# A change to a kernel

A Trainium2 kernel in raw Bass. Each change is traced through the code before it is run; then its result is given, and at the end why.

## The inputs

From the reference program:

~~~python
kernel_name = 'mk_cond_seq_d2_seqx_r4_2fb039'
~~~

The reference program's inputs, by name, type and shape:

~~~text
x: float32 [32, 256, 256]
cond_1024: float32 [32, 256]
L0_cond_norm1_w: float32 [256]
L0_cond_film1_w: float32 [256, 512]
L0_cond_film1_b: float32 [512]
L0_cond_q_w: float32 [256, 256]
L0_cond_q_b: float32 [256]
L0_cond_k_w: float32 [256, 256]
L0_cond_k_b: float32 [256]
L0_cond_v_w: float32 [256, 256]
L0_cond_v_b: float32 [256]
L0_cond_proj_w: float32 [256, 256]
L0_cond_proj_b: float32 [256]
L0_cond_norm2_w: float32 [256]
L0_cond_film2_w: float32 [256, 512]
L0_cond_film2_b: float32 [512]
L0_cond_mlp_w1: float32 [256, 1024]
L0_cond_mlp_b1: float32 [1024]
L0_cond_mlp_w2: float32 [1024, 256]
L0_cond_mlp_b2: float32 [256]
L1_cond_w_ada: float32 [256, 1536]
L1_cond_b_ada: float32 [1536]
L1_cond_w_qkv: float32 [256, 768]
L1_cond_w_proj: float32 [256, 256]
L1_cond_b_proj: float32 [256]
L1_cond_w_mlp1: float32 [256, 1024]
L1_cond_b_mlp1: float32 [1024]
L1_cond_w_mlp2: float32 [1024, 256]
L1_cond_b_mlp2: float32 [256]
~~~

## The kernel

This version passes the check below. Parts that the changes do not touch are left out, as marked.

~~~python
from contextlib import ExitStack
import concourse.bass as bass
from concourse import mybir
from concourse.alu_op_type import AluOpType as ALU
F32 = mybir.dt.float32
F32R = mybir.dt.float32r
ACT = mybir.ActivationFunctionType
AX = mybir.AxisListType.X
P = 128
EPS = 1e-6
UNROLL = 2
PEEL = 4
class Seq:
    def __init__(self, reg, off):
        self.reg, self.off = reg, off
    def back(self, n):
        return Seq(self.reg, self.off - n)
# ... lines 18 to 26 left out
    def before_first(self):
        return self.reg is None and self.off < 0
    def exists(self, n):
        return self.reg is not None or 0 <= self.off < n
class Event:
    def __init__(self, sem, per, base=0):
        self.sem, self.per, self.base = sem, per, base
    def by(self, instruction):
        instruction.then_inc(self.sem, 1)
    def wait(self, eng, seq, k=None):
        k = self.per if k is None else k
        if seq.reg is not None or seq.off * self.per + k > 0:
            eng.wait_ge(self.sem, seq.num * self.per + self.base + k)
# ... lines 40 to 47 left out
def build(nc, a, out, mod_dram):
    NB, S, D = a["x"].shape
    TH, KT = S // P, D // P
    HID = a["L0_cond_mlp_w1"].shape[1]
    HT = HID // P
    NH, CH = 16, D // 16
    assert TH == 2 and KT == 2 and HT == 8 and NB % UNROLL == 0
    root, semaphores, events = ExitStack(), ExitStack(), {}
    def allocator(stack, prefix):
        def sb(name, shape, dt=F32):
            return stack.enter_context(nc.sbuf_tensor(prefix + name, shape, dt))
        def ps(name, shape, dt=F32):
            return stack.enter_context(nc.psum_tensor(prefix + name, shape, dt))
        def sem(name):
            return semaphores.enter_context(nc.semaphore(prefix + name))
        def event(name, per=1):
# ... lines 64 to 67 left out
            else:
                events[name] = Event(semaphores.enter_context(nc.semaphore("e_" + name)), per)
            return events[name]
        return sb, ps, sem, event
    with semaphores, root:
        sb, ps, sem, event = allocator(root, "")
# ... lines 74 to 80 left out
        scale1a, shift1a = sb("scale1a", [P, KT * NB]), sb("shift1a", [P, KT * NB])
        scale1m, shift1m = sb("scale1m", [P, KT * NB]), sb("shift1m", [P, KT * NB])
        gates = sb("gates", [NB, 2 * D])
        def x_at(seq):
            return xv[:, seq.pair, seq.par]
# ... lines 86 to 88 left out
        def mm3(eng, out_ap, pairs, start=True, stop=True, skip=False):
# ... lines 90 to 129 left out
                def _(eng):
                    eng.memset(neghalf[:, :], -0.5)
                    eng.memset(ident[:, :], 0.0).then_inc(s_id, 1)
                    eng.wait_ge(s_id, 1)
                    eng.affine_select(out=ident[:, :], in_=ident[:, :], compare_op=ALU.not_equal, fill=1.0,
                                      base=0, pattern=[[-1, P]], channel_multiplier=1).then_inc(s_id, 1)
# ... lines 136 to 212 left out
                self.xhat = sb("xhat", [P, TH * D])
# ... lines 214 to 242 left out
            def root(self, eng, b):
                self.e_var.wait(eng, b)
                self.e_xhat.wait(eng, b.back(1))
                self.e_rstd.by(eng.tensor_tensor(self.rstd[:, :], self.var[:, :], neghalf[:, :], ALU.pow))
# ... lines 247 to 282 left out
            def tokens(self, b, t, h=None):
                c = slice(t * S, (t + 1) * S) if h is None else slice(t * S + h * P, t * S + (h + 1) * P)
                return self.hi[b.par][:, c], self.lo[b.par][:, c]
        def hold_weights(sb, specs):
            return {key: (sb("wt_" + key + "_hi", [P, v.shape[0] // P * v.shape[1]], F32R),
                          sb("wt_" + key + "_lo", [P, v.shape[0] // P * v.shape[1]], F32R), v) for key, v in specs}
# ... lines 289 to 310 left out
        def weight(w, k, c0, n):
            _, hi, lo, t, N, *_ = w
            return hi[:, k * N + c0:k * N + c0 + n], lo[:, k * N + c0:k * N + c0 + n]
# ... lines 314 to 344 left out
                        def _(eng):
                            emit_hi(eng, ws)
                            eng.wait_ge(s_cp, 3)
                            eng.activation(vp_hi[:, :], w_vp[:, :], ACT.Copy).then_inc(s_cp, 1)
# ... lines 349 to 395 left out
                qk = {n: sb(n, [P, KT * S], F32R) for n in ("q_hi", "q_lo", "k_hi", "k_lo")}
# ... lines 397 to 571 left out
                        def it(i):
                            f = i.back(1)
                            if f.exists(NB):
                                e_xb.wait(eng, f.back(UNROLL))
                                eng.dma_start(orow_bc[f.par][:, :], rd[f.pair, f.par, 0:D].partition_broadcast(P))\
                                   .then_inc(s_row[f.par], 16)
                        run_pipeline(eng, NB, 3, it)
        def phase_mlp(layer):
            l1 = layer == 1
            with ExitStack() as st:
# ... lines 582 to 609 left out
                        def _(eng):
                            emit_hi(eng, ws)
                        @blk.tensor
                        def _(eng):
                            for t in range(HT):
                                ins = shift_bias(eng, hbank[0], t * NB, ws["w1"], t * P, shift1m if l1 else shift0m)
                            ins.then_inc(s_mm, 1)
# ... lines 617 to 633 left out
                tmp = sb("tmp", [P, TH * D]) if l1 else None
# ... lines 635 to 641 left out
                with nc.Block() as blk:
# ... lines 643 to 692 left out
                        def it(i):
                            f, m = i, i.back(1)
                            for u in range(3):
                                gelu(m, u)
                            if f.exists(NB):
                                norm.evac_hi(eng, f)
                            gelu(m, 3)
                        run_pipeline(eng, NB, 2, it)
                    @blk.vector
                    def _(eng):
# ... lines 703 to 710 left out
                        def it(i):
# ... lines 712 to 715 left out
                            if r.exists(NB):
# ... lines 717 to 720 left out
                                if l1:
                                    e_res.wait(eng, r.back(1))
                                    t3 = tmp[:, :].rearrange("p (h n) -> p h n", h=TH)
# ... lines 724 to 739 left out
                    def _(eng):
                        def it(i):
# ... lines 742 to 744 left out
                            if m.exists(NB):
                                e_res.wait(eng, m.back(UNROLL))
                                if l1:
                                    eng.wait_ge(s_gin[m.par], (m.pair + 1) * 16)
# ... lines 749 to 753 left out
                    if l1:
                        @blk.sync
                        def _(eng):
                            gd = mod_dram[1].rearrange("(j u) n -> j u n", u=UNROLL)
                            od = out.rearrange("(j u) (h p) n -> j u p h n", u=UNROLL, p=P)
                            def it(i):
                                f, r = i, i.back(2)
                                if f.exists(NB):
                                    e_res.wait(eng, f.back(UNROLL))
                                    eng.dma_start(gbc[f.par][:, :], gd[f.pair, f.par].partition_broadcast(P))\
                                       .then_inc(s_gin[f.par], 16)
                                if r.exists(NB):
                                    e_res.wait(eng, r)
                                    eng.dma_start(od[r.pair, r.par], x_at(r)).then_inc(s_out[r.par], 16)
                            run_pipeline(eng, NB, 2, it)
                            for s in s_out:
                                eng.wait_ge(s, NB // UNROLL * 16)
        def phase_l1_attention():
            with ExitStack() as st:
                sb, ps, sem, event = allocator(st, "C_")
                sbank = banks[:2]
                stbank = banks[2:4]
                ybank, misc = banks[4], banks[5:8]
                bias_q, bias_k = sb("bias_q", [P, KT * NB]), sb("bias_k", [P, KT * NB])
# ... lines 778 to 799 stand in the diff
                            eng.dma_start(mod_dram[0], gate_row[:, :]).then_inc(s_b, 16)
                            eng.wait_ge(s_b, 32)
# ... lines 802 to 833 stand in the diff
                            eng.wait_ge(s_in, 16)
                            for k in range(KT):
                                ins = eng.matmul(misc[1][0:NB, 0:D], cv[:, k * NB:(k + 1) * NB], raw[:, k * N:(k + 1) * N],
                                                 start=k == 0, stop=k == KT - 1)
# ... lines 838 to 843 stand in the diff
                                eng.memset(seltmp[:, :], 0.0).then_inc(s_z, 1)
                                z += 1
# ... lines 846 to 852 stand in the diff
                                eng.tensor_copy(sel[name][:, :], seltmp[:, :]).then_inc(s_z, 1)
                                z += 1
                            eng.wait_ge(s_mm, 1)
                            for i, dst in enumerate((bias_q, bias_k, cv)):
# ... lines 857 to 862 stand in the diff
                            eng.tensor_tensor(brow[:, :], misc[1][0:NB, 0:D], brow[:, :], ALU.add).then_inc(s_g, 1)
                            eng.wait_ge(s_g, 2)
# ... lines 865 to 871 stand in the diff
                mhl = [sb(f"mhl{w}", [NH // 2, 2 * S], F32R) for w in range(2)]
                ysb = [sb(f"ysb{w}", [P, 2 * S]) for w in range(2)]
                yrec = sb("yrec", [P, NH])
                ytok = sb("ytok", [P, TH * D])
                y_hi, y_lo = sb("y_hi", [P, KT * S], F32R), sb("y_lo", [P, KT * S], F32R)
                xb = sb("xb", [P, TH * D])
                gbc = [sb(f"gbc{u}", [P, 2 * D]) for u in range(UNROLL)]
# ... lines 879 to 885 stand in the diff
                e_av = event("av", 4)
                e_ysb, e_y1, e_yrec, e_ytok = (event(n, 2) for n in ("ysb", "y1", "yrec", "ytok"))
                e_yhi, e_ylo = event("yhi"), event("ylo")
# ... lines 889 to 922 stand in the diff
                    def _(eng):
                        def scores(b, h):
# ... lines 925 to 932 stand in the diff
                                                 qs[b.par][:, t * S + qh * P:t * S + (qh + 1) * P],
                                                 kx[b.par][e][:, t * S:(t + 1) * S], start=True, stop=True)
                            e_s.by(ins)
                        def scores_t(b, h):
                            t, e = divmod(h, 2)
                            if h % 8 == 0:
                                eng.wait_ge(s_mdma[h // 8][b.par], (b.pair + 1) * MAX_DMAS * 16)
# ... lines 940 to 945 left out
                        def weighted_v(b, g):
                            e_exp.wait(eng, b, 4 * g + 4)
                            if g == 0:
                                e_vev.wait(eng, b)
# ... lines 950 to 960 left out
                        def max_t(b, w):
                            e_max.wait(eng, b, 8 * w + 8)
                            for qh in range(TH):
                                ins = eng.transpose(mbank(f"M{w}")[0:NH // 2, qh * P:(qh + 1) * P],
                                                    negmax[:, qh * NH + 8 * w:qh * NH + 8 * w + 8], ident[:, :])
                            e_mT.by(ins)
                        def y_tok(b, w):
# ... lines 968 to 974 left out
                        def y_chan(b):
# ... lines 976 to 980 left out
                            e_y2.by(ins)
                        def project(b):
                            e_ylo.wait(eng, b)
                            for h in range(TH):
                                ins = mm3(eng, mbank("PR")[:, h * D:(h + 1) * D], [
                                    ((y_hi[:, t * S + h * P:t * S + (h + 1) * P],
# ... lines 987 to 1104 stand in the diff
                        def maximum(b, h):
# ... lines 1106 to 1112 stand in the diff
                            e_mlo.by(eng.tensor_tensor(mhl[w][:, S:2 * S], mbank(f"M{w}")[0:NH // 2, 0:S],
                                                       mhl[w][:, 0:S].bitcast(F32), ALU.subtract))
                        def lo_bias(b, name, hi, lo, bias, e_in, e_out):
                            e_in.wait(eng, b)
                            for t in range(KT):
                                c = slice(t * S, (t + 1) * S)
# ... lines 1119 to 1128 stand in the diff
                            if w == 0:
                                e_ytok.wait(eng, b.back(1))
                            else:
                                e_ytok.wait(eng, b, 1)
                            e_yrec.by(eng.reciprocal(yrec[:, :], src[:, :, CH]))
                            e_yrec.wait(eng, b, w + 1)
                            if w == 0:
                                e_y2.wait(eng, b.back(1))
                            for q in range(TH):
                                r3 = yrec[:, q * 8:(q + 1) * 8].unsqueeze(2).broadcast_to([P, 8, CH])
# ... lines 1139 to 1192 stand in the diff
                                for h in range(TH):
# ... lines 1194 to 1223 stand in the diff
        phase_mlp(1)
def kernel(**inputs):
# ... lines 1226 to 1235 left out
    nb, _, d = aps["x"].shape
    mod_dram = nc.dram_tensor("mod_rows", [3, nb, 2 * d], F32, kind="Internal").ap()
# ... lines 1238 to 1240 left out
~~~

## The check

Each version is built for the chip and then run in the instruction-level simulator with its race detector on. The run must end, and the outputs must be finite and agree with the reference within bounds. A version can fail by a data race, a semaphore race, a deadlock, NaN or inf, wrong values, a read of memory that it has not written, or a refusal by the build. The simulator fills memory that was never written with NaN and refuses most reads of bytes that still belong to an earlier tile.

## Change 1, to the kernel above

~~~diff
--- before.py
+++ after.py
@@ -778,22 +778,30 @@
                 NT = NH // 2
                 HALF = P // 2
                 ROW_HI, ROW_LO = 3 * CH, 3 * CH + 1
-                MAX_DMAS = 4
-                sel = {n: sb("sel_" + n, [P, 4 * P], F32R) for n in ("q_hi", "q_lo", "k_hi", "k_lo")}
-                keep_half = [sb(f"keep{e}", [P, 1]) for e in range(2)]
-                one_rows = [sb(f"ones{e}", [P, 1]) for e in range(2)]
+                MAX_DMAS = 2
+                K_SLOTS = ("hi", "lo", "hi")
+                K_DMAS = 2 * len(K_SLOTS)
+                sel = {n: sb("sel_" + n, [P, 4 * P], F32R) for n in ("hi", "lo")}
+                kx = [[sb(f"kx{u}{e}", [P, NT * S], F32R) for e in range(2)] for u in range(UNROLL)]
+                wk_hi, wk_lo = sb("wk_hi", [P, KT * D], F32R), sb("wk_lo", [P, KT * D], F32R)
                 vaug = [sb(f"vaug{u}", [P, TH * NH * 32]) for u in range(UNROLL)]
-                held = hold_weights(sb, [("qkv", a["L1_cond_w_qkv"]), ("proj", a["L1_cond_w_proj"])])
+                held = hold_weights(sb, [(n, a["L1_cond_w_qkv"][:, c:c + D]) for n, c in (("q", D), ("v", 2 * D))] +
+                                    [("proj", a["L1_cond_w_proj"])])
                 with ExitStack() as pre:
                     psb, _, psem, _ = allocator(pre, "Cp_")
                     ws = load_weights(psb, psem, held)
                     cv = psb("cv", [P, KT * NB])
                     brow, gate_row = psb("brow", [NB, D]), psb("gate_row", [NB, 2 * D])
                     seltmp = psb("seltmp", [P, 4 * P])
+                    one_rows = [psb(f"ones{e}", [P, 1]) for e in range(2)]
+                    wk_raw, wk = psb("wk_raw", [P, KT * D]), psb("wk", [P, KT * D])
+                    s_wk, s_kp, s_kh = psem("wk"), psem("kp"), psem("kh")
                     s_b, s_mm, s_cv, s_pj, s_g, s_z, s_m = (psem(n) for n in ("b", "mm", "cv", "pj", "g", "z", "m"))
                     with nc.Block() as blk:
                         @blk.sync
                         def _(eng):
+                            eng.dma_start(wk_raw[:, :].rearrange("p (t n) -> p t n", t=KT),
+                                          a["L1_cond_w_qkv"][:, 0:D].rearrange("(t p) n -> p t n", p=P)).then_inc(s_wk, 16)
                             emit_loads(eng, ws)
                             eng.dma_start(brow[:, :], a["L1_cond_b_proj"].partition_broadcast(NB)).then_inc(s_b, 16)
                             eng.wait_ge(s_g, 3)
@@ -802,32 +810,40 @@
                         @blk.scalar
                         def _(eng):
                             emit_hi(eng, ws)
+                            eng.wait_ge(s_kp, 1)
+                            eng.activation(wk_hi[:, :], wk[:, :], ACT.Copy).then_inc(s_kh, 1)
+                            eng.wait_ge(s_m, 6)
+                            for u in range(UNROLL):
+                                for e in range(2):
+                                    eng.activation(kx[u][e][:, :], one_rows[e][:, 0:1].broadcast_to([P, NT * S]), ACT.Copy)
                         @blk.gpsimd
                         def _(eng):
                             for u in range(UNROLL):
                                 v4 = vaug[u][:, :].rearrange("p (k h c) -> p k h c", k=TH, c=32)
                                 eng.memset(v4[:, :, :, CH:32], 1.0)
                             for e in range(2):
-                                eng.memset(keep_half[e][:, :], 0.0).then_inc(s_m, 1)
                                 eng.memset(one_rows[e][:, :], 1.0).then_inc(s_m, 1)
-                            eng.wait_ge(s_m, 4)
-                            for e in range(2):
-                                eng.memset(keep_half[e][e * HALF:(e + 1) * HALF, :], 1.0).then_inc(s_m, 1)
-                            eng.wait_ge(s_m, 6)
+                            eng.wait_ge(s_m, 2)
                             for e in range(2):
                                 eng.affine_select(out=one_rows[e][:, :], in_=one_rows[e][:, :], compare_op=ALU.is_ge,
                                                   fill=0.0, base=-(e * HALF + ROW_HI), pattern=[[0, 1]],
                                                   channel_multiplier=1).then_inc(s_m, 1)
-                            eng.wait_ge(s_m, 8)
+                            eng.wait_ge(s_m, 4)
                             for e in range(2):
                                 eng.affine_select(out=one_rows[e][:, :], in_=one_rows[e][:, :], compare_op=ALU.is_ge,
                                                   fill=0.0, base=e * HALF + ROW_LO, pattern=[[0, 1]],
-                                                  channel_multiplier=-1)
+                                                  channel_multiplier=-1).then_inc(s_m, 1)
                         @blk.tensor
                         def _(eng):
-                            for i, c0 in enumerate((D, 0, 2 * D)):
+                            for i, n in ((0, "q"), (2, "v")):
                                 for t in range(KT):
-                                    ins = shift_bias(eng, misc[0], (i * KT + t) * NB, ws["qkv"], c0 + t * P, shift1a)
+                                    shift_bias(eng, misc[0], (i * KT + t) * NB, ws[n], t * P, shift1a)
+                            eng.wait_ge(s_kp, 1)
+                            for t in range(KT):
+                                for k in range(KT):
+                                    ins = eng.matmul(misc[0][:, (KT + t) * NB:(KT + t + 1) * NB],
+                                                     wk[:, k * D + t * P:k * D + (t + 1) * P],
+                                                     shift1a[:, k * NB:(k + 1) * NB], start=k == 0, stop=k == KT - 1)
                             ins.then_inc(s_mm, 1)
                             eng.wait_ge(s_cv, 1)
                             raw, _, _, t, N, _, s_in, _ = ws["proj"]
@@ -838,6 +854,13 @@
                             ins.then_inc(s_pj, 1)
                         @blk.vector
                         def _(eng):
+                            eng.wait_ge(s_wk, 16)
+                            for k in range(KT):
+                                for e in range(2):
+                                    d4 = wk[:, k * D + e * P:k * D + (e + 1) * P].rearrange("p (w c t) -> p w c t", w=2, c=CH)
+                                    s5 = wk_raw[:, k * D:(k + 1) * D].rearrange("p (w t e c) -> p w c t e", w=2, e=2, c=CH)
+                                    ins = eng.tensor_copy(d4, s5[:, :, :, :, e])
+                            ins.then_inc(s_kp, 1)
                             z = 0
                             for name in sel:
                                 eng.wait_ge(s_z, z)
@@ -846,7 +869,7 @@
                                 eng.wait_ge(s_z, z)
                                 d5 = seltmp[:, :].rearrange("p (u e g c) -> p u e g c", u=4, e=2, c=CH)
                                 i4 = ident[:, :].rearrange("p (u e c) -> p u e c", u=4, e=2)
-                                for slot in {"q_hi": (0, 1), "q_lo": (2,), "k_hi": (0, 2), "k_lo": (1,)}[name]:
+                                for slot in {"hi": (0, 1), "lo": (2,)}[name]:
                                     eng.tensor_copy(d5[:, :, :, slot], i4).then_inc(s_z, 1)
                                     z += 1
                                 eng.wait_ge(s_z, z)
@@ -857,6 +880,8 @@
                                 ins = eng.tensor_copy(dst[:, :], misc[0][:, i * KT * NB:(i + 1) * KT * NB])
                             ins.then_inc(s_cv, 1)
                             emit_lo(eng, ws)
+                            eng.wait_ge(s_kh, 1)
+                            eng.tensor_tensor(wk_lo[:, :], wk[:, :], wk_hi[:, :].bitcast(F32), ALU.subtract)
                             eng.wait_ge(s_pj, 1)
                             eng.wait_ge(s_b, 16)
                             eng.tensor_copy(gate_row[:, 0:D], gates[:, 0:D]).then_inc(s_g, 1)
@@ -865,7 +890,6 @@
                             eng.tensor_tensor(gate_row[:, D:2 * D], gates[:, 0:D], brow[:, :], ALU.mult).then_inc(s_g, 1)
                 qk = {n: sb(n, [P, KT * S], F32R) for n in ("q_hi", "q_lo", "k_hi", "k_lo")}
                 qs = [sb(f"qs{u}", [P, NT * S], F32R) for u in range(UNROLL)]
-                kx = [[sb(f"kx{u}{e}", [P, NT * S], F32R) for e in range(2)] for u in range(UNROLL)]
                 NP = 8
                 probs = [sb(f"probs{i}", [P, TH * S]) for i in range(NP)]
                 negmax = sb("negmax", [P, TH * NH])
@@ -879,7 +903,8 @@
                 tmp = sb("tmp", [P, TH * D])
                 e_q, e_k, e_v, e_y2, e_pr = (event(n) for n in ("q", "k", "v", "y2", "pr"))
                 e_hiq, e_hik, e_loq, e_lok, e_vev = (event(n) for n in ("hiq", "hik", "loq", "lok", "vev"))
-                e_sq, e_sk, e_sqev, e_skev0, e_skev1 = (event(n, 4) for n in ("sq", "sk", "sqev", "skev0", "skev1"))
+                e_sq, e_sqev = event("sq", 4), event("sqev", 4)
+                s_kst = [[sem(f"kst{w}{u}") for u in range(UNROLL)] for w in range(2)]
                 e_s, e_max, e_st, e_exp = (event(n, NH) for n in ("s", "max", "st", "exp"))
                 e_mT, e_mhi, e_mlo = (event(n, 2) for n in ("mT", "mhi", "mlo"))
                 s_mdma = [[sem(f"mdma{w}{u}") for u in range(UNROLL)] for w in range(2)]
@@ -889,34 +914,46 @@
                 e_xb, e_tmp, e_res = event("xb"), event("tmp"), event("res")
                 s_gin = [sem(f"gin{u}") for u in range(UNROLL)]
                 scl = 1.0 / CH
-                ORDER = [(0, "M1", 2), (2, "v", 1), (3, "Y1b", 3), (4, "T", 0), (5, "Y2", 3), (6, "q", 0),
-                         (7, "k", 0), (8, "PR", 3), (9, "M0", 1),
-                         (10, "SQ0", 0), (10, "SK0", 0), (11, "Y1a", 2), (12, "SQ1", 0), (12, "SK1", 0),
-                         (14, "SQ2", 0), (14, "SK2", 0), (15, "SQ3", 0), (15, "SK3", 0)]
-                names = [n for _, n, _ in ORDER]
-                skew = {n: k for _, n, k in ORDER}
-                assert len(ORDER) % 3 == 0
-                norm = Norm(sb, event, False, scale1a, misc[names.index("T") % 3], (e_v, 1))
+                T_PE = {"T": 0, "q": 3, "k": 6, "v": 18, "SQ0": 8, "SQ1": 10, "SQ2": 12, "SQ3": 16,
+                        "M0": 25, "M1": 33, "AV0": 37, "AV1": 41, "AV2": 46, "AV3": 49,
+                        "Y1a": 44, "Y1b": 52, "Y2": 55, "PR": 58}
+                T_ACT = {"hi_h": 1, "hi_q": 4, "hi_k": 7, "v": 19, "SQ0": 9, "SQ1": 11, "SQ2": 13, "SQ3": 17,
+                         "M0": 26, "M1": 34, "Y0": 42, "Y1": 50, "hi_y": 56}
+                T_DVE = {"stats": -4, "xhat": -2, "lo_h": 2, "lo_q": 5, "lo_k": 8, "M0": 27, "M1": 35,
+                         "Y1a": 45, "Y1b": 53, "lo_y": 57, "out": 59}
+                EARLY = 4
+                T_S, T_ST = {h: 16 + h for h in range(NH)}, {h: 32 + h for h in range(NH)}
+                def schedule(*tables):
+                    tasks = [(t + EARLY, n) for table in tables for n, t in table.items()]
+                    return [(t // NH, n) for t, n in sorted(tasks, key=lambda task: task[0] % NH)]
+                pe_order = schedule(T_S, {f"ST{h}": t for h, t in T_ST.items()}, T_PE)
+                MAX_SKEW = max(k for k, _ in pe_order)
+                def run_tasks(eng, order, work):
+                    def it(i):
+                        for k, name in order:
+                            if i.back(k).exists(NB):
+                                work(name, i.back(k))
+                    run_pipeline(eng, NB, MAX_SKEW, it)
+                ring = [(k, n) for k, n in pe_order if n in T_PE and not n.startswith("AV")]
+                names = [n for _, n in ring]
+                def mbank(name):
+                    return misc[names.index(name) % 3]
+                norm = Norm(sb, event, False, scale1a, mbank("T"), (e_v, 1))
                 freed = {"M0": (e_mlo, 1), "M1": (e_mlo, 2), "v": (e_vev, 1), "Y1a": (e_ytok, 1), "Y1b": (e_ytok, 2),
                          "T": (norm.e_lo, 1), "Y2": (e_ylo, 1), "q": (e_loq, 1), "k": (e_lok, 1), "PR": (e_tmp, 1)}
-                for u in range(4):
-                    freed[f"SQ{u}"] = (e_sqev, u + 1)
-                    freed[f"SK{u}"] = (e_skev1, u + 1)
-                def mbank(name):
-                    return misc[names.index(name) % 3]
-                def bank_free(eng, name, i):
-                    n = names.index(name)
-                    while True:
-                        n -= 3
-                        if n < 0:
-                            n += len(names)
-                            i = i.back(1)
-                        prev = i.back(skew[names[n]])
-                        if i.before_first():
-                            return
-                        if prev.exists(NB):
-                            ev, k = freed[names[n]]
-                            ev.wait(eng, prev, k)
+                freed.update({f"SQ{u}": (e_sqev, u + 1) for u in range(4)})
+                def bank_free(eng, name, b):
+                    mine = [(k, n) for k, n in ring if mbank(n) is mbank(name)]
+                    at = [n for _, n in mine].index(name)
+                    i = Seq(b.reg, b.off + mine[at][0])
+                    while not i.before_first():
+                        at -= 1
+                        if at < 0:
+                            at, i = len(mine) - 1, i.back(1)
+                        k, prev = mine[at]
+                        if i.back(k).exists(NB):
+                            ev, count = freed[prev]
+                            ev.wait(eng, i.back(k), count)
                             return
                 with nc.Block() as blk:
                     @blk.tensor
@@ -925,8 +962,8 @@
                             t, e = divmod(h, 2)
                             if h % 4 == 0:
                                 e_sqev.wait(eng, b, h // 4 + 1)
-                                e_skev0.wait(eng, b, h // 4 + 1)
-                                e_skev1.wait(eng, b, h // 4 + 1)
+                            if h % 8 == 0:
+                                eng.wait_ge(s_kst[h // 8][b.par], (b.pair + 1) * K_DMAS * 16)
                             e_max.wait(eng, b, h - 1)
                             for qh in range(TH):
                                 ins = eng.matmul(sbank[h % 2][:, qh * S:(qh + 1) * S],
@@ -987,118 +1024,101 @@
                                       y_lo[:, t * S + h * P:t * S + (h + 1) * P]),
                                      weight(ws["proj"], t, 0, D)) for t in range(KT)])
                             e_pr.by(ins)
-                        def qk_cm(b, name, c0, done):
+                        def qk_cm(b, name, w_hi, w_lo, done):
                             norm.e_lo.wait(eng, b)
                             for t in range(KT):
+                                c = [slice(k * D + t * P, k * D + (t + 1) * P) for k in range(KT)]
                                 ins = mm3(eng, mbank(name)[:, t * S:(t + 1) * S],
-                                          [(weight(ws["qkv"], k, c0 + t * P, P), norm.tokens(b, k)) for k in range(KT)])
+                                          [((w_hi[:, c[k]], w_lo[:, c[k]]), norm.tokens(b, k)) for k in range(KT)])
                             done.by(ins)
                         def v_tok(b):
                             for h in range(TH):
                                 ins = mm3(eng, mbank("v")[:, h * D:(h + 1) * D],
-                                          [(norm.tokens(b, k, h), weight(ws["qkv"], k, 2 * D, D)) for k in range(KT)])
+                                          [(norm.tokens(b, k, h), weight(ws["v"], k, 0, D)) for k in range(KT)])
                             e_v.by(ins)
-                        def stack(b, name, src, e_in, done, u):
+                        def stack(b, u):
                             if u == 0:
-                                e_in.wait(eng, b)
+                                e_loq.wait(eng, b)
                             for d in range(2):
                                 t, uu = divmod(2 * u + d, 4)
-                                for k, part in enumerate(("_hi", "_lo")):
-                                    ins = eng.matmul(mbank(f"{name}{u}")[:, d * S:(d + 1) * S],
-                                                     sel[src + part][:, uu * P:(uu + 1) * P],
-                                                     qk[src + part][:, t * S:(t + 1) * S], start=k == 0, stop=k == 1)
-                            done.by(ins)
-                        def it(i):
-                            f, m, b, r = i, i.back(1), i.back(2), i.back(3)
-                            work = {"M1": lambda: max_t(b, 1), "M0": lambda: max_t(m, 0), "v": lambda: v_tok(m),
-                                    "Y1a": lambda: y_tok(b, 0), "Y1b": lambda: y_tok(r, 1), "Y2": lambda: y_chan(r),
-                                    "T": lambda: norm.transpose(eng, f), "q": lambda: qk_cm(f, "q", D, e_q),
-                                    "k": lambda: qk_cm(f, "k", 0, e_k), "PR": lambda: project(r)}
-                            for u in range(4):
-                                work[f"SQ{u}"] = lambda u=u: stack(f, "SQ", "q", e_loq, e_sq, u)
-                                work[f"SK{u}"] = lambda u=u: stack(f, "SK", "k", e_lok, e_sk, u)
-                            for s in range(NH):
-                                if m.exists(NB):
-                                    scores(m, s)
-                                if b.exists(NB):
-                                    scores_t(b, s)
-                                if s == 1 and r.exists(NB):
-                                    weighted_v(r, 3)
-                                if s in (5, 9, 13) and b.exists(NB):
-                                    weighted_v(b, (s - 5) // 4)
-                                for slot, name, k in ORDER:
-                                    if slot == s and i.back(k).exists(NB):
-                                        bank_free(eng, name, i)
-                                        work[name]()
-                        run_pipeline(eng, NB, 3, it)
+                                for k, part in enumerate(("hi", "lo")):
+                                    ins = eng.matmul(mbank(f"SQ{u}")[:, d * S:(d + 1) * S],
+                                                     sel[part][:, uu * P:(uu + 1) * P],
+                                                     qk["q_" + part][:, t * S:(t + 1) * S], start=k == 0, stop=k == 1)
+                            e_sq.by(ins)
+                        tasks = {"T": lambda b: norm.transpose(eng, b),
+                                 "q": lambda b: qk_cm(b, "q", ws["q"][1], ws["q"][2], e_q),
+                                 "k": lambda b: qk_cm(b, "k", wk_hi, wk_lo, e_k), "v": v_tok,
+                                 "M0": lambda b: max_t(b, 0), "M1": lambda b: max_t(b, 1),
+                                 "Y1a": lambda b: y_tok(b, 0), "Y1b": lambda b: y_tok(b, 1), "Y2": y_chan, "PR": project}
+                        for u in range(4):
+                            tasks[f"SQ{u}"] = lambda b, u=u: stack(b, u)
+                            tasks[f"AV{u}"] = lambda b, u=u: weighted_v(b, u)
+                        for h in range(NH):
+                            tasks[h] = lambda b, h=h: scores(b, h)
+                            tasks[f"ST{h}"] = lambda b, h=h: scores_t(b, h)
+                        def work(name, b):
+                            if name in names:
+                                bank_free(eng, name, b)
+                            tasks[name](b)
+                        run_tasks(eng, pe_order, work)
                     @blk.scalar
                     def _(eng):
                         def exp(b, h):
                             e_st.wait(eng, b, h + 1)
                             e_av.wait(eng, b if h >= NP else b.back(1), (h - NP) // 4 + 1 if h >= NP else (h + NP) // 4 + 1)
                             e_exp.by(eng.activation(probs[h % NP][:, :], stbank[h % 2][:, :], ACT.Exp, scale=scl))
-                        def hi_bias(b, name, dst, bias, e_in, e_out, e_reader):
+                        def hi_bias(b, name, dst, bias, e_in, e_out):
                             e_in.wait(eng, b)
-                            e_reader.wait(eng, b.back(1))
                             for t in range(KT):
                                 c = slice(t * S, (t + 1) * S)
                                 ins = eng.activation(dst[:, c], mbank(name)[:, c], ACT.Identity, bias=per_seq(bias, t, b))
                             e_out.by(ins)
+                        def hi_q(b):
+                            e_sq.wait(eng, b.back(1))
+                            hi_bias(b, "q", qk["q_hi"], bias_q, e_q, e_hiq)
+                        def hi_k(b):
+                            prev = b.back(1)
+                            if not prev.before_first():
+                                for w in range(2):
+                                    eng.wait_ge(s_kst[w][prev.par], (prev.pair + 1) * K_DMAS * 16)
+                            hi_bias(b, "k", qk["k_hi"], bias_k, e_k, e_hik)
                         def stack_q(b, u):
                             e_sq.wait(eng, b, u + 1)
                             e_st.wait(eng, b.back(2), 4 * u + 4)
+                            if u == 3:
+                                e_lok.wait(eng, b)
                             e_sqev.by(eng.activation(qs[b.par][:, 2 * u * S:(2 * u + 2) * S], mbank(f"SQ{u}")[:, :], ACT.Copy))
-                        def stack_k(b, u):
-                            e_sk.wait(eng, b, u + 1)
-                            e_skev0.by(eng.activation(kx[b.par][0][:, 2 * u * S:(2 * u + 2) * S], mbank(f"SK{u}")[:, :],
-                                                      ACT.Identity, bias=one_rows[0][:, 0:1], scale=keep_half[0][:, 0:1]))
                         def max_hi(b, w):
                             e_mT.wait(eng, b, w + 1)
-                            if True:
-                                prev = b.back(1)
-                                if not prev.before_first():
-                                    eng.wait_ge(s_mdma[w][prev.par], (prev.pair + 1) * MAX_DMAS * 16)
+                            prev = b.back(1)
+                            if not prev.before_first():
+                                eng.wait_ge(s_mdma[w][prev.par], (prev.pair + 1) * MAX_DMAS * 16)
                             e_mhi.by(eng.activation(mhl[w][:, 0:S], mbank(f"M{w}")[0:NH // 2, 0:S], ACT.Copy))
                         def y_out(b, w):
                             e_av.wait(eng, b, 2 * w + 2)
                             e_y1.wait(eng, b.back(1), w + 1)
                             e_ysb.by(eng.activation(ysb[w][:, :], ybank[:, :], ACT.Copy))
-                        def it(i):
-                            f, m, b, r = i, i.back(1), i.back(2), i.back(3)
-                            for s in range(NH):
-                                if b.exists(NB):
-                                    exp(b, s)
-                                if s == 0 and b.exists(NB):
-                                    max_hi(b, 1)
-                                if s == 2 and r.exists(NB):
-                                    y_out(r, 1)
-                                if s == 3 and m.exists(NB):
-                                    e_v.wait(eng, m)
-                                    e_av.wait(eng, m.back(2))
-                                    v4 = vaug[m.par][:, :].rearrange("p (k h c) -> p k h c", k=TH, c=32)
-                                    s4 = mbank("v")[:, :].rearrange("p (k h c) -> p k h c", k=TH, c=CH)
-                                    for kh in range(TH):
-                                        ins = eng.activation(v4[:, kh, :, 0:CH], s4[:, kh], ACT.Copy)
-                                    e_vev.by(ins)
-                                if s == 5 and f.exists(NB):
-                                    norm.evac_hi(eng, f)
-                                if s == 6 and r.exists(NB):
-                                    e_y2.wait(eng, r)
-                                    e_pr.wait(eng, r.back(1))
-                                    e_yhi.by(eng.activation(y_hi[:, :], mbank("Y2")[:, :], ACT.Copy))
-                                if s == 7 and f.exists(NB):
-                                    hi_bias(f, "q", qk["q_hi"], bias_q, e_q, e_hiq, e_sq)
-                                if s == 8 and f.exists(NB):
-                                    hi_bias(f, "k", qk["k_hi"], bias_k, e_k, e_hik, e_sk)
-                                if s == 10 and m.exists(NB):
-                                    max_hi(m, 0)
-                                if s == 10 and b.exists(NB):
-                                    y_out(b, 0)
-                                if s in (11, 13, 14, 15) and f.exists(NB):
-                                    u = {11: 0, 13: 1, 14: 2, 15: 3}[s]
-                                    stack_q(f, u)
-                                    stack_k(f, u)
-                        run_pipeline(eng, NB, 3, it)
+                        def hi_y(b):
+                            e_y2.wait(eng, b)
+                            e_pr.wait(eng, b.back(1))
+                            e_yhi.by(eng.activation(y_hi[:, :], mbank("Y2")[:, :], ACT.Copy))
+                        def v_out(b):
+                            e_v.wait(eng, b)
+                            e_av.wait(eng, b.back(2))
+                            v4 = vaug[b.par][:, :].rearrange("p (k h c) -> p k h c", k=TH, c=32)
+                            s4 = mbank("v")[:, :].rearrange("p (k h c) -> p k h c", k=TH, c=CH)
+                            for kh in range(TH):
+                                ins = eng.activation(v4[:, kh, :, 0:CH], s4[:, kh], ACT.Copy)
+                            e_vev.by(ins)
+                        tasks = {"hi_h": lambda b: norm.evac_hi(eng, b), "hi_q": hi_q, "hi_k": hi_k, "v": v_out,
+                                 "M0": lambda b: max_hi(b, 0), "M1": lambda b: max_hi(b, 1),
+                                 "Y0": lambda b: y_out(b, 0), "Y1": lambda b: y_out(b, 1), "hi_y": hi_y}
+                        for u in range(4):
+                            tasks[f"SQ{u}"] = lambda b, u=u: stack_q(b, u)
+                        for h in range(NH):
+                            tasks[h] = lambda b, h=h: exp(b, h)
+                        run_tasks(eng, schedule(T_ST, T_ACT), lambda name, b: tasks[name](b))
                     @blk.vector
                     def _(eng):
                         n3 = negmax[:, :].rearrange("p (q h) -> p q h", q=TH)
@@ -1106,7 +1126,8 @@
                             e_s.wait(eng, b, h + 1)
                             if h % 8 == 0:
                                 e_mT.wait(eng, b.back(1), h // 8 + 1)
-                            e_max.by(eng.tensor_reduce(n3[:, :, h], sbank[h % 2][:, :].rearrange("p (q k) -> p q k", q=TH),
+                            col = h // 8 * 8 + h % 2 * 4 + h % 8 // 2
+                            e_max.by(eng.tensor_reduce(n3[:, :, col], sbank[h % 2][:, :].rearrange("p (q k) -> p q k", q=TH),
                                                        AX, ALU.max, negate=True))
                         def max_lo(b, w):
                             e_mhi.wait(eng, b, w + 1)
@@ -1119,10 +1140,9 @@
                                 ins = eng.scalar_tensor_tensor(out=lo[:, c], in0=mbank(name)[:, c], scalar=per_seq(bias, t, b),
                                                                in1=hi[:, c].bitcast(F32), op0=ALU.add, op1=ALU.subtract)
                             e_out.by(ins)
-                        def stack_k(b, u):
-                            e_skev0.wait(eng, b, u + 1)
-                            e_skev1.by(eng.tensor_scalar(kx[b.par][1][:, 2 * u * S:(2 * u + 2) * S], mbank(f"SK{u}")[:, :],
-                                                         keep_half[1][:, 0:1], one_rows[1][:, 0:1], ALU.mult, ALU.add))
+                        def lo_k(b):
+                            e_st.wait(eng, b.back(2), 8)
+                            lo_bias(b, "k", qk["k_hi"], qk["k_lo"], bias_k, e_hik, e_lok)
                         def y_norm(b, w):
                             e_y1.wait(eng, b, w + 1)
                             src = mbank("Y1" + "ab"[w])[:, :].rearrange("p (a c) -> p a c", c=32)
@@ -1139,54 +1159,30 @@
                                 o3 = ytok[:, q * D + w * P:q * D + (w + 1) * P].rearrange("p (a c) -> p a c", c=CH)
                                 ins = eng.tensor_tensor(o3, src[:, q * 8:(q + 1) * 8, 0:CH], r3, ALU.mult)
                             e_ytok.by(ins)
+                        def lo_y(b):
+                            e_yhi.wait(eng, b)
+                            e_ylo.by(eng.tensor_tensor(y_lo[:, :], mbank("Y2")[:, :], y_hi[:, :].bitcast(F32), ALU.subtract))
+                        def gated(b):
+                            e_pr.wait(eng, b)
+                            e_xb.wait(eng, b)
+                            e_res.wait(eng, b.back(1))
+                            p3 = mbank("PR")[:, :].rearrange("p (h n) -> p h n", h=TH)
+                            t3 = tmp[:, :].rearrange("p (h n) -> p h n", h=TH)
+                            for h in range(TH):
+                                ins = eng.tensor_tensor(t3[:, h], p3[:, h], gbc[b.par][:, 0:D], ALU.mult)
+                            e_tmp.by(ins)
+                        tasks = {"stats": lambda b: norm.stats(eng, b), "xhat": lambda b: norm.normalize(eng, b),
+                                 "lo_h": lambda b: norm.evac_lo(eng, b),
+                                 "lo_q": lambda b: lo_bias(b, "q", qk["q_hi"], qk["q_lo"], bias_q, e_hiq, e_loq),
+                                 "lo_k": lo_k, "M0": lambda b: max_lo(b, 0), "M1": lambda b: max_lo(b, 1),
+                                 "Y1a": lambda b: y_norm(b, 0), "Y1b": lambda b: y_norm(b, 1), "lo_y": lo_y, "out": gated}
+                        for h in range(NH):
+                            tasks[h] = lambda b, h=h: maximum(b, h)
+                        run_tasks(eng, schedule(T_S, T_DVE), lambda name, b: tasks[name](b))
+                    @blk.gpsimd
+                    def _(eng):
                         def it(i):
-                            f, m, b, r = i, i.back(1), i.back(2), i.back(3)
-                            for s in range(NH):
-                                if m.exists(NB):
-                                    maximum(m, s)
-                                if s == 0 and b.exists(NB):
-                                    max_lo(b, 1)
-                                if s == 1 and f.exists(NB):
-                                    norm.stats(eng, f)
-                                if s == 3 and r.exists(NB):
-                                    y_norm(r, 1)
-                                if s == 3 and f.exists(NB):
-                                    norm.normalize(eng, f)
-                                if s == 5 and f.exists(NB):
-                                    norm.evac_lo(eng, f)
-                                if s == 6 and r.exists(NB):
-                                    e_yhi.wait(eng, r)
-                                    e_ylo.by(eng.tensor_tensor(y_lo[:, :], mbank("Y2")[:, :], y_hi[:, :].bitcast(F32),
-                                                               ALU.subtract))
-                                if s == 7 and f.exists(NB):
-                                    lo_bias(f, "q", qk["q_hi"], qk["q_lo"], bias_q, e_hiq, e_loq)
-                                if s == 8 and f.exists(NB):
-                                    lo_bias(f, "k", qk["k_hi"], qk["k_lo"], bias_k, e_hik, e_lok)
-                                if s == 9 and r.exists(NB):
-                                    e_pr.wait(eng, r)
-                                    e_res.wait(eng, r.back(1))
-                                    e_xb.wait(eng, r)
-                                    p3 = mbank("PR")[:, :].rearrange("p (h n) -> p h n", h=TH)
-                                    t3 = tmp[:, :].rearrange("p (h n) -> p h n", h=TH)
-                                    for h in range(TH):
-                                        ins = eng.tensor_tensor(t3[:, h], p3[:, h], gbc[r.par][:, 0:D], ALU.mult)
-                                    e_tmp.by(ins)
-                                    e_tmp.wait(eng, r)
-                                    e_res.by(eng.tensor_tensor(x_at(r), t3, xb[:, :].rearrange("p (h n) -> p h n", h=TH),
-                                                               ALU.add))
-                                if s == 10 and m.exists(NB):
-                                    max_lo(m, 0)
-                                if s == 12 and b.exists(NB):
-                                    y_norm(b, 0)
-                                if s in (11, 13, 14, 15) and f.exists(NB):
-                                    stack_k(f, {11: 0, 13: 1, 14: 2, 15: 3}[s])
-                        run_pipeline(eng, NB, 3, it)
-                    @blk.gpsimd
-                    def _(eng):
-                        def it(i):
-                            if i.exists(NB):
-                                norm.root(eng, i)
-                            r = i.back(3)
+                            r = i.back(MAX_SKEW)
                             if r.exists(NB):
                                 e_res.wait(eng, r.back(1))
                                 eng.wait_ge(s_gin[r.par], (r.pair + 1) * 16)
@@ -1194,30 +1190,44 @@
                                     ins = eng.tensor_tensor(xb[:, h * D:(h + 1) * D], x_at(r)[:, h], gbc[r.par][:, D:2 * D],
                                                             ALU.add)
                                 e_xb.by(ins)
-                        run_pipeline(eng, NB, 3, it)
+                            if i.exists(NB):
+                                norm.root(eng, i)
+                            if r.exists(NB):
+                                e_xb.wait(eng, r)
+                                e_tmp.wait(eng, r)
+                                eng.drain()
+                                e_res.by(eng.tensor_tensor(x_at(r), tmp[:, :].rearrange("p (h n) -> p h n", h=TH),
+                                                           xb[:, :].rearrange("p (h n) -> p h n", h=TH), ALU.add))
+                        run_pipeline(eng, NB, MAX_SKEW, it)
                     @blk.sync
                     def _(eng):
                         gd = mod_dram[0].rearrange("(j u) n -> j u n", u=UNROLL)
+                        def place_k(b, w):
+                            if w == 0:
+                                e_lok.wait(eng, b)
+                            else:
+                                e_sqev.wait(eng, b)
+                            for e in range(2):
+                                for slot, part in enumerate(K_SLOTS):
+                                    row = e * HALF + slot * CH
+                                    dst = kx[b.par][e][row:row + CH, 4 * w * S:(4 * w + 4) * S]
+                                    src = qk["k_" + part][w * HALF:(w + 1) * HALF, e * S:(e + 1) * S]
+                                    eng.dma_start(dst.bitcast(F32).rearrange("c (t n) -> c t n", t=4), src.bitcast(F32))\
+                                       .then_inc(s_kst[w][b.par], 16)
                         def place_max(b, w):
                             e_mlo.wait(eng, b, w + 1)
-                            for e in range(2):
-                                for c, r0 in enumerate((ROW_HI, ROW_LO)):
-                                    row = e * HALF + r0
-                                    dst = qs[b.par][row:row + 1, 4 * w * S:(4 * w + 4) * S]
-                                    eng.dma_start(dst.bitcast(F32).rearrange("p (t n) -> p t n", t=4),
-                                                  mhl[w][e:NH // 2:2, c * S:(c + 1) * S].bitcast(F32))\
-                                       .then_inc(s_mdma[w][b.par], 16)
-                        def it(i):
-                            m, b, r = i.back(1), i.back(2), i.back(3)
-                            if b.exists(NB):
-                                place_max(b, 1)
-                            if b.exists(NB):
-                                e_res.wait(eng, b.back(UNROLL))
-                                eng.dma_start(gbc[b.par][:, :], gd[b.pair, b.par].partition_broadcast(P))\
-                                   .then_inc(s_gin[b.par], 16)
-                            if m.exists(NB):
-                                place_max(m, 0)
-                        run_pipeline(eng, NB, 3, it)
+                            for c, row in enumerate((ROW_HI, ROW_LO)):
+                                dst = qs[b.par][row::HALF, 4 * w * S:(4 * w + 4) * S]
+                                eng.dma_start(dst.bitcast(F32).rearrange("p (t n) -> p t n", t=4),
+                                              mhl[w][:, c * S:(c + 1) * S].bitcast(F32)).then_inc(s_mdma[w][b.par], 16)
+                        def load_gates(b):
+                            e_res.wait(eng, b.back(UNROLL))
+                            eng.dma_start(gbc[b.par][:, :], gd[b.pair, b.par].partition_broadcast(P))\
+                               .then_inc(s_gin[b.par], 16)
+                        T_SP = {"k0": 9, "k1": 18, "M0": 28, "M1": 36, "gates": 40}
+                        tasks = {"k0": lambda b: place_k(b, 0), "k1": lambda b: place_k(b, 1),
+                                 "M0": lambda b: place_max(b, 0), "M1": lambda b: place_max(b, 1), "gates": load_gates}
+                        run_tasks(eng, schedule(T_SP), lambda name, b: tasks[name](b))
         phase_l0_attention()
         phase_mlp(0)
         phase_l1_attention()
~~~

### Trace

**Step 1, hunks in order.**
- Setup: MAX_DMAS 4→2, K_SLOTS and K_DMAS=6 new; `sel` keeps "hi","lo"; `keep_half` gone; `kx` moved before the `pre` stack; `wk_hi/wk_lo` new; held weights split into q, v, proj.
- Pre block: `wk_raw`, `wk`, `s_wk`, `s_kp`, `s_kh` new; ACT fills `kx` from `one_rows`; `s_m` counts change; k bias comes from `wk`.
- Events: `e_sk`, `e_skev0/1` go; `s_kst[w][u]` comes.
- Order: time tables, `schedule`, `run_tasks`, a 14-entry ring over 3 `misc` banks, new `bank_free`.
- PE, ACT, DVE: tasks replace slot code; `stack_k` goes; `maximum` writes a permuted column.
- GpSimd: residual add moves here, with a drain.
- SP: `place_k` (6 DMAs per half), `place_max` (2 DMAs).

**Step 2, k permutation.** `d4` is `(w c t)` of tile e, `s5` is column w·128+t·32+e·16+c. So row w·64+c·4+t of k tile e is head 8w+2t+e, channel c. `place_k` reads `[w*HALF:(w+1)*HALF, e*S:(e+1)*S]`, 64 rows in order (c,t), and writes `c (t n)` at columns 4w·S. Tile 4w+t of `kx[.][e]` thus holds head 2(4w+t)+e at rows e·64+slot·16+c. `sel` puts q head 2·tile+e at e·64+g·16+c. These agree. Slots: q is (hi,hi,lo), k is (hi,lo,hi), giving hi·hi+hi·lo+lo·hi. The bias matmul uses the same permuted `wk`, in columns (KT+t)·NB, which `i=1` copies to `bias_k`. Values hold.

**Step 3, are all rows of kx written?** DMA writes rows 0-47 or 64-111 only. ACT first copies `one_rows[e]` over all NT·S columns. `one_rows`: memsets bring `s_m` to 2, first selects keep p≥e·64+48 (4), second keep p≤e·64+49 (6); ACT waits `s_m, 6`. Rows 48,49 or 112,113 are one, the rest zero, so the other head's half contributes nothing. `kx` is allocated outside `pre`, so it survives it. Closed. The Copy's input is a step-0 fp32 SBUF operand on ACT; output is F32R in SBUF.

**Step 4, pre block order.** DVE waits `s_wk, 16`, copies four times, increments `s_kp` on the last; DVE is strict FIFO. PE and ACT wait `s_kp, 1`. `wk_lo` waits `s_kh, 1`. No engine's wait here points back at a later instruction of its own chain. `sel` takes 2 slots for hi and 1 for lo, with z following.

**Step 5, max rows.** Column h//8·8+h%2·4+h%8//2 puts e·4+t inside group w. `mhl[w]` row e·4+t goes to `qs[row::HALF]`, partitions 48 and 112 (or 49 and 113), then t, then n. Matches. Two DMAs of 16 are 32, and `MAX_DMAS * 16` is 32 in both printed waits. `e_max` counts 8w+8 cover the eight permuted columns, whatever their order.

**Step 6, are the DMA shapes accepted?** `dst` is [16,4,256] against [64,256], and [2,4,256] against [8,256]. Elements match: 16384 and 2048. Partitions step only in dim 0 on both sides, so the Trainium skill's warning on DMA patterns that step partitions in a later dim does not bite. Old code paired [1,4,256] with [4,256]; that has a unit dim, so it is weaker evidence. This stays a residual builder risk.

**Step 7, reuse of kx and k.** Can `place_k(b,0)` overwrite columns that b-2 still reads? It waits `e_lok(b)`; `lo_k` waits `e_st.wait(eng, b.back(2), 8)`, so heads 0-7 of `scores_t(b-2)` are complete, and scores came earlier on PE. For w=1 it waits full `e_sqev(b)`; `stack_q` u=3 waits e_st 16 of b-2 and `e_lok(b)`. Closed. `hi_k(b)` waits both `s_kst` halves of b-1 before rewriting `k_hi`; `k_lo` is behind `e_hik`. First trips b=0,1 skip or need no earlier waits.

**Step 8, semaphore race on s_kst?** Each pair adds 96. PE waits (pair+1)·96 before scores 0 and 8. `place_k(b+2)` can start only after the `e_st` counts of b, which follow PE's waits. ACT's wait in `hi_k(b+1)` precedes `hi_k(b+2)`, `e_lok(b+2)` and then the DMAs. No later increment reaches an older wait. `s_mdma` is ordered likewise through `e_mT` and `e_mhi` of b+2.

**Step 9, deadlock by time.** A task at t runs at 16b+t+4 on every engine, so waits that point to an earlier t close no cycle. PE: S0 (16) needs SQ0 evacuation 9 and k0 at 9; S8 (24) needs k1 at 18; S12 (28) needs SQ3 at 17. ST0 (32) needs SP M0 28; ST8 (40) needs 36. AV0 37/exp3 35, AV1 41/39, AV2 46/43, AV3 49/47. exp8 (40) needs AV0; exp0 (32) needs prior AV2 at 30; exp4 (36) prior AV3 at 33. Y1a 44/Y0 42, Y1b 52/50, Y2 55/53, PR 58/57. v_out 19 needs prior-but-one AV3 at 17. hi_k 7 needs prior k1 at 2. lo_k 8 needs ST7 of b-2 at 7. stack_q u=0 (9) needs ST3 at 3; u=3 (17) needs ST15 at 15. Largest time 63 gives skew 3, equal to MAX_SKEW.

**Step 10, the ring.** Slots sorted: SQ2, Y1a, T, SQ3, M1, v, q, Y1b, k, Y2, SQ0, M0, SQ1, PR.
- Bank 0: SQ2(0), SQ3(4), q(7), Y2(11), SQ1(14); releases at 1, 5, 9, 13, 15.
- Bank 1: Y1a(0), M1(5), Y1b(8), SQ0(12), PR(14); releases 1, 7, 9, 13, 15.
- Bank 2: T(4), v(6), k(10), M0(13); releases 6, 7, 12, 15.

Only v against `lo_h` ties, at 6. DVE's slot 6 starts with `maximum` 2, whose scores stand before v on PE; then `lo_h` needs `hi_h` at 5. No cycle. Each release follows both ACT and DVE readers (`e_lok` after `e_hik`, `e_mlo` after `e_mhi`), so no bank collision. In the first trip `i.back(k).exists` fails until `before_first`; in the tail absent occupants are skipped to an older one. With PEEL=4 the register loop has i≥4, so skew 3 exists.

**Step 11, does v_tok see its tokens?** Its own lines carry no wait, but `qk_cm(b)` waited `norm.e_lo(b)` earlier on PE. Good.

**Step 12, GpSimd residual.** Trip i: xb(i-3) waits `e_res(i-4)` and `s_gin`, issued by SP in trip i-1 slot 12; root(i) needs stats at slot 0; then `e_tmp(i-3)` from DVE slot 15. DVE's xhat (slot 2) needs root(i), which stands before the tmp wait, so no cycle. `e_xb` covers GpSimd's own read-after-write. All operands lie in SBUF. `gated` rewrites tmp after `e_res(b-1)`, and `gbc` reloads after `e_res(b-2)`.

**Step 13, space.** The hi and lo weight bytes are unchanged in sum; `sel` halves. `kx` beside `pre` adds no more than the later `qs` and `probs` do after it. Total semaphores are not printed.

**Step 14, forecast.** No fault was found. The riskiest new access is the `place_k` DMA into `kx`, closed by `e_st.wait(eng, b.back(2), 8)` and the u=3 wait. What remains is the builder's view of the DMA shapes and the left-out lines. A pass is expected.

Verdict before the run: it passes the check (chance of passing: 80 in 100).

### Result

The version passed the check.

## Why change 1 passed

A near version deadlocked:

~~~text
DeadlockException: Deadlock detected!
simulate(): machine quiescent with 6 timeline(s) still parked — deadlock:
  Core 0: PL waits for DVE, DVE waits for PL.
  The program has branches, so an instruction said to be still to come may never run.
  Core 0: PL is stuck at I-6313 (TensorTensor, kernel.py:1198): e_tmp (Sem218) is 31 and must be >= 32. DVE I-7647 (TensorTensor, kernel.py:725) would add 1, but comes 61 instructions after I-6507, where DVE is stuck; 5 more instructions would add to it.
[cut]
~~~

From that version to this one:

~~~diff
--- before.py
+++ after.py
@@ -917,9 +917,9 @@
                 T_PE = {"T": 0, "q": 3, "k": 6, "v": 18, "SQ0": 8, "SQ1": 10, "SQ2": 12, "SQ3": 16,
                         "M0": 25, "M1": 33, "AV0": 37, "AV1": 41, "AV2": 46, "AV3": 49,
-                        "Y1a": 44, "Y1b": 52, "Y2": 55, "PR": 59}
+                        "Y1a": 44, "Y1b": 52, "Y2": 55, "PR": 58}
                 T_ACT = {"hi_h": 1, "hi_q": 4, "hi_k": 7, "v": 19, "SQ0": 9, "SQ1": 11, "SQ2": 13, "SQ3": 17,
                          "M0": 26, "M1": 34, "Y0": 42, "Y1": 50, "hi_y": 56}
                 T_DVE = {"stats": -4, "xhat": -2, "lo_h": 2, "lo_q": 5, "lo_k": 8, "M0": 27, "M1": 35,
-                         "Y1a": 45, "Y1b": 53, "lo_y": 57, "out": 60}
+                         "Y1a": 45, "Y1b": 53, "lo_y": 57, "out": 59}
                 EARLY = 4
                 T_S, T_ST = {h: 16 + h for h in range(NH)}, {h: 32 + h for h in range(NH)}
@@ -1196,4 +1196,5 @@
                                 e_xb.wait(eng, r)
                                 e_tmp.wait(eng, r)
+                                eng.drain()
                                 e_res.by(eng.tensor_tensor(x_at(r), tmp[:, :].rearrange("p (h n) -> p h n", h=TH),
                                                            xb[:, :].rearrange("p (h n) -> p h n", h=TH), ALU.add))
~~~

The code decides this, through a rule of its own. `run_tasks` walks `run_pipeline(eng, NB, MAX_SKEW, it)`, and `MAX_SKEW` is the largest skew in `pe_order` alone, so no DVE, ACT or SP task may have a larger skew.

In the passing version "out" is 59: 59+4=63, skew 3, slot 15. "PR" is 58: 62, skew 3, slot 14. `MAX_SKEW` is 3, so the last sequence's `gated` still gets a trip.

In the near version "PR" at 59 gives 63, still skew 3, but "out" at 60 gives 64, skew 4, slot 0. The last `gated` would need one trip more than `MAX_SKEW` provides. GpSimd waits for it at `e_tmp.wait(eng, r)`.

The message fits: PL is stuck with `e_tmp` at 31, needing 32. The next printed DVE increment is I-7647 at kernel.py:725, a line inside `phase_mlp`, 61 instructions beyond DVE's stop at I-6507. DVE had therefore likely left the attention loop. What I-6507 is goes unprinted; an end-of-block wait is likely.

The added `eng.drain()` follows the stuck wait and supplies no `e_tmp` increment, so the tables explain the cure. Tables without the drain: not run.

On a chip. No chip run of this version is shown, and a pass in the simulator leaves that open.

The trace in hindsight. The forecast was right. Step 9 decided it: "Largest time 63 gives skew 3, equal to MAX_SKEW", recounted 59+4=63 and 63//16=3. It did not remark that `MAX_SKEW` comes from PE alone.

Step 9 is false in "on every engine": GpSimd uses no table; step 12 treats it. Step 7 is false in "First trips b=0,1 skip or need no earlier waits": `hi_k(1)` waits on both `s_kst` halves of sequence 0. Step 10 is false in "In the first trip `i.back(k).exists` fails until `before_first`": in trip 0, "k" finds "T" of sequence 0 in its bank and "SQ1" finds "q" of sequence 0, and each waits on it. The ring slots, banks and releases of step 10 recount correctly.

Step 10's register loop and step 13's space comparison rested on left-out lines. The pass settles step 6's shape doubt and step 13's space and semaphore doubt for this build and simulator.

To carry over. When software-pipelined task tables share one trip count, check that each engine's largest (time + offset) // period is no greater than the skew that sets the count, and trace the last sequence's final task, especially where that skew is taken from one engine's table.
